# A change to a kernel

A Trainium2 kernel in raw Bass. Each change is traced through the code before it is run; then its result is given, and at the end why.

## The inputs

From the reference program:

~~~python
kernel_name = 'mk_adaln_ffn_d1_seqx_r8_79a960'
_drawn_inputs = setup_inputs
def setup_inputs(seed: int=0):
    np.random.seed(seed)
    _w = jnp.asarray
    def _rec_inputs():
        import jax
        import jax.numpy as jnp
        _rk = jax.random.key(seed)
        x = -7.109e-05 + 0.9999 * jax.random.normal(jax.random.fold_in(_rk, 1), (64, 32, 512), jnp.float32)
        _lenS = 32 - jax.random.randint(jax.random.fold_in(_rk, 7), (64,), 0, max(1, 32 // 4) + 1, jnp.int32)
        _lenS2 = 32 - jax.random.randint(jax.random.fold_in(_rk, 8), (64,), 0, max(1, 32 // 4) + 1, jnp.int32)
        itok_B_0_15 = jax.random.randint(jax.random.fold_in(_rk, 11), (64,), 0, 16, jnp.int32)
        return (x, itok_B_0_15)
    x, itok_B_0_15 = _rec_inputs()
    def _L0_cond_setup():
        import jax, jax.numpy as jnp
        import numpy as np
        NUM_CONDITIONS = 16
        IN_CH = 32
        OUT_CH = 32
        B = 64
        T = 512
        key = jax.random.key(seed)
        k_x, k_w, k_c = jax.random.split(key, 3)
        x = jax.random.normal(k_x, (B, IN_CH, T), dtype=jnp.float32)
        bound = float(np.sqrt(6.0 / IN_CH))
        weights = jax.random.uniform(k_w, (NUM_CONDITIONS, IN_CH, OUT_CH), dtype=jnp.float32, minval=-bound, maxval=bound)
        condition = jax.random.randint(k_c, (B,), 0, NUM_CONDITIONS, dtype=jnp.int64)
        return {'x': x, 'weights': weights, 'condition': condition}
    _L0_cond_all = _L0_cond_setup()
    _L0_cond_in = {k: v for k, v in _L0_cond_all.items() if k in ('weights',)}
    del _L0_cond_all
    def _L0_ffn_setup():
        import jax, jax.numpy as jnp
        import numpy as np
        N_EXPERTS = 28
        TOP_K = 2
        RANK = 8
        LORA_ALPHA = 16
        SCALING = LORA_ALPHA / RANK
        TEMP = 1.0
        key = jax.random.key(seed)
        ks = jax.random.split(key, 5)
        B, S, D_IN, D_OUT = (4, 256, 512, 512)
        x = jax.random.normal(ks[0], (B, S, D_IN), dtype=jnp.float32)
        base_W = jax.random.normal(ks[1], (D_OUT, D_IN), dtype=jnp.float32) * (1.0 / np.sqrt(D_IN))
        gate_W = jax.random.normal(ks[2], (N_EXPERTS, D_IN), dtype=jnp.float32) * (1.0 / np.sqrt(D_IN))
        lora_A = jax.random.normal(ks[3], (N_EXPERTS, RANK, D_IN), dtype=jnp.float32) * (1.0 / np.sqrt(D_IN))
        lora_B = jax.random.normal(ks[4], (N_EXPERTS, D_OUT, RANK), dtype=jnp.float32) * 0.01
        return {'x': x, 'base_W': base_W, 'gate_W': gate_W, 'lora_A': lora_A, 'lora_B': lora_B}
    _L0_ffn_all = _L0_ffn_setup()
    _L0_ffn_in = {k: v for k, v in _L0_ffn_all.items() if k in ('base_W', 'gate_W', 'lora_A', 'lora_B')}
    del _L0_ffn_all
    return {'x': x, 'itok_B_0_15': itok_B_0_15, 'L0_cond_weights': _L0_cond_in['weights'], 'L0_ffn_base_W': _L0_ffn_in['base_W'], 'L0_ffn_gate_W': _L0_ffn_in['gate_W'], 'L0_ffn_lora_A': _L0_ffn_in['lora_A'], 'L0_ffn_lora_B': _L0_ffn_in['lora_B']}
def setup_inputs(seed=0):
    import zlib
    import numpy as np
    out = dict(_drawn_inputs(seed))
    spreads = {}
    factors = {}
    for name, (base, spread) in spreads.items():
        noise = np.random.default_rng([zlib.crc32(name.encode()), seed]).standard_normal(out[name].shape)
        drawn = base * np.exp(spread * noise) if base else spread * noise
        out[name] = jnp.asarray(drawn.astype(out[name].dtype))
    for name, factor in factors.items():
        out[name] = (out[name] * factor).astype(out[name].dtype)
    return out
~~~

## The kernel

This version passes the check below.

~~~python
from contextlib import ExitStack
import concourse.bass as bass
from concourse import mybir
F32 = mybir.dt.float32
F32R = mybir.dt.float32r
I32 = mybir.dt.int32
U32 = mybir.dt.uint32
ALU = mybir.AluOpType
ACT = mybir.ActivationFunctionType
P = 128
TOP8 = 8
SCALING = 16 / 8
AHEAD = 4
def mixed_lora_ffn(nc, x, condition, mix_weights, base_wT, hl_wT, lora_b, out):
    ROWS, T = x.shape
    NUM_COND, C, _ = mix_weights.shape
    ER, D_OUT = lora_b.shape
    E = hl_wT.shape[1] - ER
    RANK = ER // E
    HL = ER + E
    BATCHES = P // C
    GROUPS = ROWS // P
    TC = T // P
    EC = 2
    EK = ER // EC
    XW = T + P
    assert GROUPS % 2 == 0 and T % P == 0 and EK <= P and HL <= 512 and D_OUT <= 512
    x_g = x.rearrange("(g p) t -> g p t", p=P)
    out_g = out.rearrange("(g p) t -> g p t", p=P)
    cond_g = condition.rearrange("(g b) -> g b", b=BATCHES)
    base_v = base_wT.rearrange("(k p) n -> p k n", p=P)
    hl_v = hl_wT.rearrange("(k p) n -> p k n", p=P)
    lora_b_v = lora_b.rearrange("(k p) n -> p k n", p=EK)
    with ExitStack() as ctx:
        def sb(name, shape, dt=F32):
            return ctx.enter_context(nc.sbuf_tensor(name, shape, dt))
        def ps(name, shape):
            return ctx.enter_context(nc.psum_tensor(name, shape, F32))
        def sem(name):
            return ctx.enter_context(nc.semaphore(name))
        xw = sb("xw", [P, GROUPS, XW])
        xw_hi = sb("xw_hi", [P, XW], F32R)
        xw_lo = sb("xw_lo", [P, XW], F32R)
        y_hi = sb("y_hi", [P, TC, P], F32R)
        y_lo = sb("y_lo", [P, TC, P], F32R)
        hl_w = sb("hl_w", [P, TC, HL])
        hl_w_hi = sb("hl_w_hi", [P, TC, HL], F32R)
        hl_w_lo = sb("hl_w_lo", [P, TC, HL], F32R)
        base_w = sb("base_w", [P, TC, D_OUT])
        base_w_hi = sb("base_w_hi", [P, TC, D_OUT], F32R)
        base_w_lo = sb("base_w_lo", [P, TC, D_OUT], F32R)
        lb = sb("lb", [P, EC, D_OUT])
        lb_hi = sb("lb_hi", [P, EC, D_OUT], F32R)
        lb_lo = sb("lb_lo", [P, EC, D_OUT], F32R)
        gated = sb("gated", [P, ER])
        gT_hi = sb("gT_hi", [P, EC, P], F32R)
        gT_lo = sb("gT_lo", [P, EC, P], F32R)
        ident = sb("ident", [P, P])
        expert_i = sb("expert_i", [P, E], I32)
        expert = sb("expert", [P, E])
        logit = sb("logit", [P, E])
        top = sb("top", [P, TOP8])
        top_at = sb("top_at", [P, TOP8], U32)
        top_atf = sb("top_atf", [P, 2])
        ratio = sb("ratio", [P, 1])
        halfsum = sb("halfsum", [P, 1])
        norm = sb("norm", [P, 1])
        second = sb("second", [P, E])
        gate = sb("gate", [P, E])
        result = sb("result", [P, 2, D_OUT])
        yT_ps = ps("yT_ps", [P, TC, P])
        hl_ps = ps("hl_ps", [P, 512])
        gT_ps = ps("gT_ps", [P, EC, 256])
        out_ps = [ps(f"out_ps{i}", [P, D_OUT]) for i in range(2)]
        h_ps = hl_ps[:, 0:ER].rearrange("p (e r) -> p e r", r=RANK)
        blocks_zeroed = sem("blocks_zeroed")
        group_loaded = [sem(f"group_loaded{i}") for i in range(2)]
        hl_w_loaded = sem("hl_w_loaded")
        base_w_loaded = [sem(f"base_w_loaded{k}") for k in range(TC)]
        lb_loaded = sem("lb_loaded")
        hl_w_hi_ready = sem("hl_w_hi_ready")
        hl_w_lo_ready = sem("hl_w_lo_ready")
        base_w_hi_ready = sem("base_w_hi_ready")
        base_w_lo_ready = sem("base_w_lo_ready")
        lb_hi_ready = sem("lb_hi_ready")
        lb_lo_ready = sem("lb_lo_ready")
        ident_zeroed = sem("ident_zeroed")
        ident_ready = sem("ident_ready")
        expert_i_ready = sem("expert_i_ready")
        expert_ready = sem("expert_ready")
        xw_hi_ready = sem("xw_hi_ready")
        xw_lo_ready = sem("xw_lo_ready")
        mixed = sem("mixed")
        y_hi_ready = sem("y_hi_ready")
        y_lo_ready = sem("y_lo_ready")
        hl_done = sem("hl_done")
        logit_ready = sem("logit_ready")
        top_ready = sem("top_ready")
        top_at_ready = sem("top_at_ready")
        top_atf_ready = sem("top_atf_ready")
        ratio_ready = sem("ratio_ready")
        halfsum_ready = sem("halfsum_ready")
        norm_ready = sem("norm_ready")
        second_ready = sem("second_ready")
        gate_ready = sem("gate_ready")
        gated_ready = sem("gated_ready")
        turned = sem("turned")
        gT_hi_ready = sem("gT_hi_ready")
        gT_lo_ready = sem("gT_lo_ready")
        out_done = sem("out_done")
        result_ready = sem("result_ready")
        stored = [sem(f"stored{i}") for i in range(2)]
        LOAD = 16 * (1 + BATCHES)
        PAIRS = (GROUPS - 2) // 2
        block = ctx.enter_context(nc.Block())
        @block.sync
        def _(sp):
            def load(half, odd):
                g = 2 * half + odd
                if not isinstance(half, int) or half > 0:
                    sp.wait_ge(group_loaded[odd], LOAD * half)
                sp.dma_start(xw[:, bass.ds(g, 1), 0:T].rearrange("p a t -> p (a t)"),
                             x_g[bass.ds(g, 1)].rearrange("a p t -> (a p) t")).then_inc(group_loaded[odd], 16)
                if isinstance(half, int) and g == 0:
                    sp.wait_ge(blocks_zeroed, 1)
                for b in range(BATCHES):
                    c = sp.value_load(cond_g[bass.ds(g, 1), b:b + 1], min_val=0, max_val=NUM_COND - 1)
                    sp.dma_start(xw[b * C:(b + 1) * C, bass.ds(g, 1), T + b * C:T + (b + 1) * C]
                                 .rearrange("p a d -> p (a d)"),
                                 mix_weights[bass.ds(c, 1)].rearrange("a c d -> (a c) d")
                                 ).then_inc(group_loaded[odd], 16)
            def store(half, odd):
                g = 2 * half + odd
                sp.wait_ge(result_ready, g + 1)
                sp.dma_start(out_g[bass.ds(g, 1)].rearrange("a p t -> (a p) t"),
                             result[:, odd, :]).then_inc(stored[odd], 16)
            for g in range(AHEAD):
                load(g // 2, g % 2)
            with sp.Fori(0, (GROUPS - AHEAD) // 2) as half:
                load(half + AHEAD // 2, 0)
                store(half, 0)
                load(half + AHEAD // 2, 1)
                store(half, 1)
            for g in range(GROUPS - AHEAD, GROUPS):
                store(g // 2, g % 2)
            for odd in range(2):
                sp.wait_ge(stored[odd], 16 * (GROUPS // 2))
        @block.gpsimd
        def _(pool):
            nc.gpsimd.memset(ident[:], 0.0).then_inc(ident_zeroed, 1)
            nc.gpsimd.iota(expert_i[:], pattern=[[1, E]], base=0, channel_multiplier=0).then_inc(expert_i_ready, 1)
            pool.wait_ge(ident_zeroed, 1)
            nc.gpsimd.affine_select(out=ident[:], in_=ident[:], compare_op=ALU.not_equal, fill=1.0, base=0,
                                    pattern=[[-1, P]], channel_multiplier=1).then_inc(ident_ready, 1)
            pool.wait_ge(expert_i_ready, 1)
            nc.gpsimd.tensor_copy(expert[:], expert_i[:]).then_inc(expert_ready, 1)
            def split_lo(g):
                pool.wait_ge(xw_hi_ready, g + 1)
                if not isinstance(g, int) or g > 0:
                    pool.wait_ge(mixed, g)
                nc.gpsimd.tensor_tensor(xw_lo[:], xw[:, bass.ds(g, 1), :].rearrange("p a t -> p (a t)"),
                                        xw_hi[:].bitcast(F32), ALU.subtract).then_inc(xw_lo_ready, 1)
            split_lo(0)
            with pool.Fori(1, GROUPS) as g:
                split_lo(g)
        @block.scalar
        def _(act):
            act.dma_start(hl_w[:], hl_v).then_inc(hl_w_loaded, 16)
            for k in range(TC):
                act.dma_start(base_w[:, k, :], base_v[:, k, :]).then_inc(base_w_loaded[k], 16)
            act.dma_start(lb[0:EK], lora_b_v).then_inc(lb_loaded, 16)
            def split_hi(half, odd):
                g = 2 * half + odd
                act.wait_ge(group_loaded[odd], LOAD * (half + 1))
                if not isinstance(g, int) or g > 0:
                    act.wait_ge(mixed, g)
                    act.wait_ge(xw_lo_ready, g)
                nc.scalar.copy(xw_hi[:], xw[:, bass.ds(g, 1), :].rearrange("p a t -> p (a t)")
                               ).then_inc(xw_hi_ready, 1)
            def mixed_hi(g):
                act.wait_ge(mixed, g + 1)
                if not isinstance(g, int) or g > 0:
                    act.wait_ge(y_lo_ready, g)
                nc.scalar.copy(y_hi[:], yT_ps[:]).then_inc(y_hi_ready, 1)
            def gate_ratio(g):
                act.wait_ge(top_ready, g + 1)
                if not isinstance(g, int) or g > 0:
                    act.wait_ge(gate_ready, g)
                    act.wait_ge(halfsum_ready, g)
                nc.scalar.activation(ratio[:], top[:, 0:1], ACT.Exp, bias=top[:, 1:2], scale=-1.0
                                     ).then_inc(ratio_ready, 1)
                act.wait_ge(top_at_ready, g + 1)
                nc.scalar.copy(top_atf[:], top_at[:, 0:2]).then_inc(top_atf_ready, 1)
            def turned_hi(g):
                act.wait_ge(turned, g + 1)
                if not isinstance(g, int) or g > 0:
                    act.wait_ge(out_done, g)
                    act.wait_ge(gT_lo_ready, g)
                nc.scalar.copy(gT_hi[0:EK], gT_ps[0:EK, :, 0:P]).then_inc(gT_hi_ready, 1)
            split_hi(0, 0)
            act.wait_ge(hl_w_loaded, 16)
            nc.scalar.copy(hl_w_hi[:], hl_w[:]).then_inc(hl_w_hi_ready, 1)
            mixed_hi(0)
            for k in range(TC):
                act.wait_ge(base_w_loaded[k], 16)
                nc.scalar.copy(base_w_hi[:, k, :], base_w[:, k, :]).then_inc(base_w_hi_ready, 1)
            split_hi(0, 1)
            gate_ratio(0)
            act.wait_ge(lb_loaded, 16)
            nc.scalar.copy(lb_hi[0:EK], lb[0:EK]).then_inc(lb_hi_ready, 1)
            mixed_hi(1)
            def pair(half):
                for odd in (0, 1):
                    g = 2 * half + 1 + odd
                    turned_hi(g - 1)
                    split_hi(half + 1, odd)
                    gate_ratio(g)
                    mixed_hi(g + 1)
            pair(0)
            with act.Fori(1, PAIRS) as half:
                pair(half)
            turned_hi(GROUPS - 2)
            gate_ratio(GROUPS - 1)
            turned_hi(GROUPS - 1)
        @block.vector
        def _(dve):
            nc.vector.memset(xw[:, :, T:XW], 0.0).then_inc(blocks_zeroed, 1)
            def mixed_lo(g):
                dve.wait_ge(y_hi_ready, g + 1)
                nc.vector.tensor_tensor(y_lo[:], yT_ps[:], y_hi[:].bitcast(F32), ALU.subtract
                                        ).then_inc(y_lo_ready, 1)
            def top_two(g):
                dve.wait_ge(hl_done, g + 1)
                nc.vector.tensor_copy(logit[:], hl_ps[:, ER:HL]).then_inc(logit_ready, 1)
                dve.wait_ge(expert_ready, 1)
                dve.wait_ge(logit_ready, g + 1)
                if not isinstance(g, int) or g > 0:
                    dve.wait_ge(ratio_ready, g)
                nc.vector.max(top[:], logit[:]).then_inc(top_ready, 1)
                dve.wait_ge(expert_ready, 1)
                dve.wait_ge(top_ready, g + 1)
                if not isinstance(g, int) or g > 0:
                    dve.wait_ge(top_atf_ready, g)
                nc.vector.max_index(top_at[:], top[:], logit[:]).then_inc(top_at_ready, 1)
            def gating(g):
                dve.wait_ge(ratio_ready, g + 1)
                nc.vector.tensor_scalar(halfsum[:], ratio[:], 1.0, 1.0 / SCALING, ALU.add, ALU.mult
                                        ).then_inc(halfsum_ready, 1)
                dve.wait_ge(top_atf_ready, g + 1)
                nc.vector.tensor_scalar(second[:], expert[:], top_atf[:, 1:2], ratio[:], ALU.is_equal, ALU.mult
                                        ).then_inc(second_ready, 1)
                dve.wait_ge(halfsum_ready, g + 1)
                nc.vector.reciprocal(norm[:], halfsum[:]).then_inc(norm_ready, 1)
                dve.wait_ge(second_ready, g + 1)
                nc.vector.scalar_tensor_tensor(gate[:], expert[:], top_atf[:, 0:1], second[:],
                                               ALU.is_equal, ALU.add).then_inc(gate_ready, 1)
                dve.wait_ge(norm_ready, g + 1)
                dve.wait_ge(gate_ready, g + 1)
                if not isinstance(g, int) or g > 0:
                    dve.wait_ge(turned, g)
                nc.vector.scalar_tensor_tensor(gated[:].rearrange("p (e r) -> p e r", r=RANK), h_ps, norm[:, 0:1],
                                               gate[:].unsqueeze(2).broadcast_to([P, E, RANK]),
                                               ALU.mult, ALU.mult).then_inc(gated_ready, 1)
            def turned_lo(g):
                dve.wait_ge(gT_hi_ready, g + 1)
                if not isinstance(g, int) or g > 0:
                    dve.wait_ge(out_done, g)
                nc.vector.tensor_tensor(gT_lo[0:EK], gT_ps[0:EK, :, 0:P], gT_hi[0:EK].bitcast(F32), ALU.subtract
                                        ).then_inc(gT_lo_ready, 1)
            def finish(half, odd):
                g = 2 * half + odd
                dve.wait_ge(out_done, g + 1)
                if not isinstance(half, int) or half > 0:
                    dve.wait_ge(stored[odd], 16 * half)
                nc.vector.tensor_tensor(result[:, odd, :], out_ps[odd][:],
                                        xw[:, bass.ds(g, 1), 0:T].rearrange("p a t -> p (a t)"), ALU.add
                                        ).then_inc(result_ready, 1)
            dve.wait_ge(hl_w_hi_ready, 1)
            nc.vector.tensor_tensor(hl_w_lo[:], hl_w[:], hl_w_hi[:].bitcast(F32), ALU.subtract
                                    ).then_inc(hl_w_lo_ready, 1)
            mixed_lo(0)
            for k in range(TC):
                dve.wait_ge(base_w_hi_ready, k + 1)
                nc.vector.tensor_tensor(base_w_lo[:, k, :], base_w[:, k, :], base_w_hi[:, k, :].bitcast(F32),
                                        ALU.subtract).then_inc(base_w_lo_ready, 1)
            top_two(0)
            gating(0)
            dve.wait_ge(lb_hi_ready, 1)
            nc.vector.tensor_tensor(lb_lo[0:EK], lb[0:EK], lb_hi[0:EK].bitcast(F32), ALU.subtract
                                    ).then_inc(lb_lo_ready, 1)
            mixed_lo(1)
            def pair(half):
                for odd in (0, 1):
                    g = 2 * half + 1 + odd
                    turned_lo(g - 1)
                    top_two(g)
                    gating(g)
                    mixed_lo(g + 1)
                    finish(half, odd)
            pair(0)
            with dve.Fori(1, PAIRS) as half:
                pair(half)
            turned_lo(GROUPS - 2)
            top_two(GROUPS - 1)
            gating(GROUPS - 1)
            turned_lo(GROUPS - 1)
            finish(GROUPS // 2 - 1, 0)
            finish(GROUPS // 2 - 1, 1)
        @block.tensor
        def _(pe):
            def three(dst, hi, lo, w_hi, w_lo, start, stop):
                nc.tensor.matmul(dst, hi, w_hi, start=start, stop=False)
                nc.tensor.matmul(dst, hi, w_lo, start=False, stop=False)
                return nc.tensor.matmul(dst, lo, w_hi, start=False, stop=stop)
            def mix(g):
                pe.wait_ge(xw_hi_ready, g + 1)
                pe.wait_ge(xw_lo_ready, g + 1)
                if not isinstance(g, int) or g > 0:
                    pe.wait_ge(y_hi_ready, g)
                    pe.wait_ge(y_lo_ready, g)
                for k in range(TC):
                    last = three(yT_ps[:, k, :], xw_hi[:, k * P:(k + 1) * P], xw_lo[:, k * P:(k + 1) * P],
                                 xw_hi[:, T:XW], xw_lo[:, T:XW], start=True, stop=True)
                last.then_inc(mixed, 1)
            def project(g):
                if isinstance(g, int) and g == 0:
                    pe.wait_ge(hl_w_hi_ready, 1)
                    pe.wait_ge(hl_w_lo_ready, 1)
                pe.wait_ge(y_hi_ready, g + 1)
                if not isinstance(g, int) or g > 0:
                    pe.wait_ge(gated_ready, g)
                for k in range(TC):
                    nc.tensor.matmul(hl_ps[:, 0:HL], y_hi[:, k, :], hl_w_hi[:, k, :], start=(k == 0), stop=False)
                    nc.tensor.matmul(hl_ps[:, 0:HL], y_hi[:, k, :], hl_w_lo[:, k, :], start=False, stop=False)
                pe.wait_ge(y_lo_ready, g + 1)
                for k in range(TC):
                    last = nc.tensor.matmul(hl_ps[:, 0:HL], y_lo[:, k, :], hl_w_hi[:, k, :], start=False,
                                            stop=(k == TC - 1))
                last.then_inc(hl_done, 1)
            def base(g, bank, k0, k1):
                if k0 == 0 and (not isinstance(g, int) or g > 1):
                    pe.wait_ge(result_ready, g - 1)
                for k in range(k0, k1):
                    if isinstance(g, int) and g == 0:
                        pe.wait_ge(base_w_hi_ready, k + 1)
                        pe.wait_ge(base_w_lo_ready, k + 1)
                    three(out_ps[bank][:], y_hi[:, k, :], y_lo[:, k, :], base_w_hi[:, k, :], base_w_lo[:, k, :],
                          start=(k == 0), stop=False)
            def turn(g):
                if isinstance(g, int) and g == 0:
                    pe.wait_ge(ident_ready, 1)
                pe.wait_ge(gated_ready, g + 1)
                if not isinstance(g, int) or g > 0:
                    pe.wait_ge(gT_hi_ready, g)
                    pe.wait_ge(gT_lo_ready, g)
                for h in range(EC):
                    last = nc.tensor.transpose(gT_ps[0:EK, h, 0:P], gated[:, h * EK:(h + 1) * EK], ident[:])
                last.then_inc(turned, 1)
            def lora(g, bank):
                if isinstance(g, int) and g == 0:
                    pe.wait_ge(lb_hi_ready, 1)
                    pe.wait_ge(lb_lo_ready, 1)
                pe.wait_ge(gT_hi_ready, g + 1)
                pe.wait_ge(gT_lo_ready, g + 1)
                for h in range(EC):
                    last = three(out_ps[bank][:], gT_hi[0:EK, h, :], gT_lo[0:EK, h, :], lb_hi[0:EK, h, :],
                                 lb_lo[0:EK, h, :], start=False, stop=(h == EC - 1))
                last.then_inc(out_done, 1)
            mix(0)
            project(0)
            base(0, 0, 0, TC)
            mix(1)
            def pair(half):
                for odd in (0, 1):
                    g = 2 * half + 1 + odd
                    turn(g - 1)
                    project(g)
                    base(g, 1 - odd, 0, TC)
                    mix(g + 1)
                    lora(g - 1, odd)
            pair(0)
            with pe.Fori(1, PAIRS) as half:
                pair(half)
            last_g = GROUPS - 1
            turn(last_g - 1)
            project(last_g)
            base(last_g, 1, 0, TC // 2)
            lora(last_g - 1, 0)
            turn(last_g)
            base(last_g, 1, TC // 2, TC)
            lora(last_g, 1)
def kernel(x, itok_B_0_15, L0_cond_weights, L0_ffn_base_W, L0_ffn_gate_W, L0_ffn_lora_A, L0_ffn_lora_B):
    import numpy as np
    import concourse.bacc as bacc
    from concourse.bass_utils import run_bass_kernel_spmd
    B, C, T = x.shape
    E, R, _ = L0_ffn_lora_A.shape
    D_OUT = L0_ffn_base_W.shape[0]
    lora_aT = np.asarray(L0_ffn_lora_A).reshape(E * R, T).T
    arrays = {
        "x": np.ascontiguousarray(np.asarray(x).reshape(B * C, T)),
        "condition": np.ascontiguousarray(itok_B_0_15),
        "mix_weights": np.ascontiguousarray(L0_cond_weights),
        "base_wT": np.ascontiguousarray(np.asarray(L0_ffn_base_W).T),
        "hl_wT": np.ascontiguousarray(np.concatenate([lora_aT, np.asarray(L0_ffn_gate_W).T], axis=1)),
        "lora_b": np.ascontiguousarray(np.asarray(L0_ffn_lora_B).transpose(0, 2, 1).reshape(E * R, D_OUT)),
    }
    nc = bacc.Bacc("TRN2", target_bir_lowering=False, num_devices=1)
    args = [nc.dram_tensor(name, a.shape, mybir.dt.from_np(a.dtype), kind="ExternalInput").ap()
            for name, a in arrays.items()]
    out = nc.dram_tensor("out", (B * C, D_OUT), F32, kind="ExternalOutput").ap()
    mixed_lora_ffn(nc, *args, out)
    r = run_bass_kernel_spmd(nc, [arrays], core_ids=[0])
    return r.results[0]["out"].reshape(B, C, D_OUT)
~~~

## The check

Each version is built for the chip and then run in the instruction-level simulator with its race detector on. The run must end, and the outputs must be finite and agree with the reference within bounds. A version can fail by a data race, a semaphore race, a deadlock, NaN or inf, wrong values, a read of memory that it has not written, or a refusal by the build. The simulator fills memory that was never written with NaN and refuses most reads of bytes that still belong to an earlier tile.

## Change 1, to the kernel above

~~~diff
--- before.py
+++ after.py
@@ -11,9 +11,9 @@
 TOP8 = 8
 SCALING = 16 / 8
 AHEAD = 4
-def mixed_lora_ffn(nc, x, condition, mix_weights, base_wT, hl_wT, lora_b, out):
+def mixed_lora_ffn(nc, x, row_condition, mix_weights, base_wT, hl_wT, lora_b, out):
     ROWS, T = x.shape
-    NUM_COND, C, _ = mix_weights.shape
+    C = mix_weights.shape[1]
     ER, D_OUT = lora_b.shape
     E = hl_wT.shape[1] - ER
     RANK = ER // E
@@ -23,11 +23,10 @@
     TC = T // P
     EC = 2
     EK = ER // EC
-    XW = T + P
     assert GROUPS % 2 == 0 and T % P == 0 and EK <= P and HL <= 512 and D_OUT <= 512
     x_g = x.rearrange("(g p) t -> g p t", p=P)
     out_g = out.rearrange("(g p) t -> g p t", p=P)
-    cond_g = condition.rearrange("(g b) -> g b", b=BATCHES)
+    mix_rows = mix_weights.rearrange("n c d -> (n c) d")
     base_v = base_wT.rearrange("(k p) n -> p k n", p=P)
     hl_v = hl_wT.rearrange("(k p) n -> p k n", p=P)
     lora_b_v = lora_b.rearrange("(k p) n -> p k n", p=EK)
@@ -38,9 +37,14 @@
             return ctx.enter_context(nc.psum_tensor(name, shape, F32))
         def sem(name):
             return ctx.enter_context(nc.semaphore(name))
-        xw = sb("xw", [P, GROUPS, XW])
-        xw_hi = sb("xw_hi", [P, XW], F32R)
-        xw_lo = sb("xw_lo", [P, XW], F32R)
+        x_all = sb("x_all", [P, GROUPS, T])
+        mix_all = sb("mix_all", [P, GROUPS, C])
+        x_now = sb("x_now", [P, T])
+        blocks = sb("blocks", [P, P])
+        row_cond = sb("row_cond", [P, GROUPS], I32)
+        row = sb("row", [P, GROUPS], I32)
+        channel = sb("channel", [P, GROUPS], I32)
+        mix_row = sb("mix_row", [P, GROUPS], U32)
         y_hi = sb("y_hi", [P, TC, P], F32R)
         y_lo = sb("y_lo", [P, TC, P], F32R)
         hl_w = sb("hl_w", [P, TC, HL])
@@ -74,7 +78,12 @@
         out_ps = [ps(f"out_ps{i}", [P, D_OUT]) for i in range(2)]
         h_ps = hl_ps[:, 0:ER].rearrange("p (e r) -> p e r", r=RANK)
         blocks_zeroed = sem("blocks_zeroed")
-        group_loaded = [sem(f"group_loaded{i}") for i in range(2)]
+        x_loaded = [sem(f"x_loaded{i}") for i in range(2)]
+        row_cond_loaded = sem("row_cond_loaded")
+        row_ready = sem("row_ready")
+        channel_ready = sem("channel_ready")
+        mix_row_ready = sem("mix_row_ready")
+        mix_gathered = [sem(f"mix_gathered{g}") for g in range(GROUPS)]
         hl_w_loaded = sem("hl_w_loaded")
         base_w_loaded = [sem(f"base_w_loaded{k}") for k in range(TC)]
         lb_loaded = sem("lb_loaded")
@@ -88,8 +97,8 @@
         ident_ready = sem("ident_ready")
         expert_i_ready = sem("expert_i_ready")
         expert_ready = sem("expert_ready")
-        xw_hi_ready = sem("xw_hi_ready")
-        xw_lo_ready = sem("xw_lo_ready")
+        x_staged = sem("x_staged")
+        blocks_placed = sem("blocks_placed")
         mixed = sem("mixed")
         y_hi_ready = sem("y_hi_ready")
         y_lo_ready = sem("y_lo_ready")
@@ -110,7 +119,6 @@
         out_done = sem("out_done")
         result_ready = sem("result_ready")
         stored = [sem(f"stored{i}") for i in range(2)]
-        LOAD = 16 * (1 + BATCHES)
         PAIRS = (GROUPS - 2) // 2
         block = ctx.enter_context(nc.Block())
         @block.sync
@@ -118,22 +126,15 @@
             def load(half, odd):
                 g = 2 * half + odd
                 if not isinstance(half, int) or half > 0:
-                    sp.wait_ge(group_loaded[odd], LOAD * half)
-                sp.dma_start(xw[:, bass.ds(g, 1), 0:T].rearrange("p a t -> p (a t)"),
-                             x_g[bass.ds(g, 1)].rearrange("a p t -> (a p) t")).then_inc(group_loaded[odd], 16)
-                if isinstance(half, int) and g == 0:
-                    sp.wait_ge(blocks_zeroed, 1)
-                for b in range(BATCHES):
-                    c = sp.value_load(cond_g[bass.ds(g, 1), b:b + 1], min_val=0, max_val=NUM_COND - 1)
-                    sp.dma_start(xw[b * C:(b + 1) * C, bass.ds(g, 1), T + b * C:T + (b + 1) * C]
-                                 .rearrange("p a d -> p (a d)"),
-                                 mix_weights[bass.ds(c, 1)].rearrange("a c d -> (a c) d")
-                                 ).then_inc(group_loaded[odd], 16)
+                    sp.wait_ge(x_loaded[odd], 16 * half)
+                sp.dma_start(x_all[:, bass.ds(g, 1), :].rearrange("p a t -> p (a t)"),
+                             x_g[bass.ds(g, 1)].rearrange("a p t -> (a p) t")).then_inc(x_loaded[odd], 16)
             def store(half, odd):
                 g = 2 * half + odd
                 sp.wait_ge(result_ready, g + 1)
                 sp.dma_start(out_g[bass.ds(g, 1)].rearrange("a p t -> (a p) t"),
                              result[:, odd, :]).then_inc(stored[odd], 16)
+            sp.dma_start(row_cond[:], row_condition).then_inc(row_cond_loaded, 16)
             for g in range(AHEAD):
                 load(g // 2, g % 2)
             with sp.Fori(0, (GROUPS - AHEAD) // 2) as half:
@@ -147,36 +148,53 @@
                 sp.wait_ge(stored[odd], 16 * (GROUPS // 2))
         @block.gpsimd
         def _(pool):
+            nc.gpsimd.iota(row[:], pattern=[[0, GROUPS]], base=0, channel_multiplier=1).then_inc(row_ready, 1)
+            nc.gpsimd.iota(expert_i[:], pattern=[[1, E]], base=0, channel_multiplier=0).then_inc(expert_i_ready, 1)
             nc.gpsimd.memset(ident[:], 0.0).then_inc(ident_zeroed, 1)
-            nc.gpsimd.iota(expert_i[:], pattern=[[1, E]], base=0, channel_multiplier=0).then_inc(expert_i_ready, 1)
+            pool.wait_ge(mix_row_ready, 1)
+            def gather(g):
+                nc.gpsimd.indirect_dma_start(
+                    out=mix_all[:, g, :], out_offset=None, in_=mix_rows,
+                    in_offset=bass.IndirectOffsetOnAxis(ap=mix_row[:, g:g + 1], axis=0),
+                ).then_inc(mix_gathered[g], 16)
+            def place(g):
+                if isinstance(g, int) and g == 0:
+                    pool.wait_ge(blocks_zeroed, 1)
+                else:
+                    pool.wait_ge(mixed, g)
+                for b in range(BATCHES):
+                    last = nc.gpsimd.tensor_copy(
+                        blocks[b * C:(b + 1) * C, b * C:(b + 1) * C],
+                        mix_all[b * C:(b + 1) * C, bass.ds(g, 1), :].rearrange("p a d -> p (a d)"))
+                last.then_inc(blocks_placed, 1)
+            gather(0)
+            gather(1)
+            pool.wait_ge(mix_gathered[0], 16)
+            place(0)
             pool.wait_ge(ident_zeroed, 1)
             nc.gpsimd.affine_select(out=ident[:], in_=ident[:], compare_op=ALU.not_equal, fill=1.0, base=0,
                                     pattern=[[-1, P]], channel_multiplier=1).then_inc(ident_ready, 1)
             pool.wait_ge(expert_i_ready, 1)
             nc.gpsimd.tensor_copy(expert[:], expert_i[:]).then_inc(expert_ready, 1)
-            def split_lo(g):
-                pool.wait_ge(xw_hi_ready, g + 1)
-                if not isinstance(g, int) or g > 0:
-                    pool.wait_ge(mixed, g)
-                nc.gpsimd.tensor_tensor(xw_lo[:], xw[:, bass.ds(g, 1), :].rearrange("p a t -> p (a t)"),
-                                        xw_hi[:].bitcast(F32), ALU.subtract).then_inc(xw_lo_ready, 1)
-            split_lo(0)
+            for g in range(2, GROUPS):
+                gather(g)
+            for g in range(1, GROUPS):
+                pool.wait_ge(mix_gathered[g], 16)
             with pool.Fori(1, GROUPS) as g:
-                split_lo(g)
+                place(g)
         @block.scalar
         def _(act):
             act.dma_start(hl_w[:], hl_v).then_inc(hl_w_loaded, 16)
             for k in range(TC):
                 act.dma_start(base_w[:, k, :], base_v[:, k, :]).then_inc(base_w_loaded[k], 16)
             act.dma_start(lb[0:EK], lora_b_v).then_inc(lb_loaded, 16)
-            def split_hi(half, odd):
+            def stage_x(half, odd):
                 g = 2 * half + odd
-                act.wait_ge(group_loaded[odd], LOAD * (half + 1))
+                act.wait_ge(x_loaded[odd], 16 * (half + 1))
                 if not isinstance(g, int) or g > 0:
                     act.wait_ge(mixed, g)
-                    act.wait_ge(xw_lo_ready, g)
-                nc.scalar.copy(xw_hi[:], xw[:, bass.ds(g, 1), :].rearrange("p a t -> p (a t)")
-                               ).then_inc(xw_hi_ready, 1)
+                nc.scalar.copy(x_now[:], x_all[:, bass.ds(g, 1), :].rearrange("p a t -> p (a t)")
+                               ).then_inc(x_staged, 1)
             def mixed_hi(g):
                 act.wait_ge(mixed, g + 1)
                 if not isinstance(g, int) or g > 0:
@@ -197,14 +215,14 @@
                     act.wait_ge(out_done, g)
                     act.wait_ge(gT_lo_ready, g)
                 nc.scalar.copy(gT_hi[0:EK], gT_ps[0:EK, :, 0:P]).then_inc(gT_hi_ready, 1)
-            split_hi(0, 0)
+            stage_x(0, 0)
             act.wait_ge(hl_w_loaded, 16)
             nc.scalar.copy(hl_w_hi[:], hl_w[:]).then_inc(hl_w_hi_ready, 1)
             mixed_hi(0)
             for k in range(TC):
                 act.wait_ge(base_w_loaded[k], 16)
                 nc.scalar.copy(base_w_hi[:, k, :], base_w[:, k, :]).then_inc(base_w_hi_ready, 1)
-            split_hi(0, 1)
+            stage_x(0, 1)
             gate_ratio(0)
             act.wait_ge(lb_loaded, 16)
             nc.scalar.copy(lb_hi[0:EK], lb[0:EK]).then_inc(lb_hi_ready, 1)
@@ -213,7 +231,7 @@
                 for odd in (0, 1):
                     g = 2 * half + 1 + odd
                     turned_hi(g - 1)
-                    split_hi(half + 1, odd)
+                    stage_x(half + 1, odd)
                     gate_ratio(g)
                     mixed_hi(g + 1)
             pair(0)
@@ -224,7 +242,13 @@
             turned_hi(GROUPS - 1)
         @block.vector
         def _(dve):
-            nc.vector.memset(xw[:, :, T:XW], 0.0).then_inc(blocks_zeroed, 1)
+            nc.vector.memset(blocks[:], 0.0).then_inc(blocks_zeroed, 1)
+            dve.wait_ge(row_ready, 1)
+            nc.vector.tensor_single_scalar(channel[:], row[:], C - 1, ALU.bitwise_and).then_inc(channel_ready, 1)
+            dve.wait_ge(channel_ready, 1)
+            dve.wait_ge(row_cond_loaded, 16)
+            nc.vector.scalar_tensor_tensor(mix_row[:], row_cond[:], float(C), channel[:], ALU.mult, ALU.add
+                                           ).then_inc(mix_row_ready, 1)
             def mixed_lo(g):
                 dve.wait_ge(y_hi_ready, g + 1)
                 nc.vector.tensor_tensor(y_lo[:], yT_ps[:], y_hi[:].bitcast(F32), ALU.subtract
@@ -273,7 +297,7 @@
                 if not isinstance(half, int) or half > 0:
                     dve.wait_ge(stored[odd], 16 * half)
                 nc.vector.tensor_tensor(result[:, odd, :], out_ps[odd][:],
-                                        xw[:, bass.ds(g, 1), 0:T].rearrange("p a t -> p (a t)"), ALU.add
+                                        x_all[:, bass.ds(g, 1), :].rearrange("p a t -> p (a t)"), ALU.add
                                         ).then_inc(result_ready, 1)
             dve.wait_ge(hl_w_hi_ready, 1)
             nc.vector.tensor_tensor(hl_w_lo[:], hl_w[:], hl_w_hi[:].bitcast(F32), ALU.subtract
@@ -313,14 +337,14 @@
                 nc.tensor.matmul(dst, hi, w_lo, start=False, stop=False)
                 return nc.tensor.matmul(dst, lo, w_hi, start=False, stop=stop)
             def mix(g):
-                pe.wait_ge(xw_hi_ready, g + 1)
-                pe.wait_ge(xw_lo_ready, g + 1)
+                pe.wait_ge(x_staged, g + 1)
+                pe.wait_ge(blocks_placed, g + 1)
                 if not isinstance(g, int) or g > 0:
                     pe.wait_ge(y_hi_ready, g)
                     pe.wait_ge(y_lo_ready, g)
                 for k in range(TC):
-                    last = three(yT_ps[:, k, :], xw_hi[:, k * P:(k + 1) * P], xw_lo[:, k * P:(k + 1) * P],
-                                 xw_hi[:, T:XW], xw_lo[:, T:XW], start=True, stop=True)
+                    last = nc.tensor.matmul(yT_ps[:, k, :], x_now[:, k * P:(k + 1) * P], blocks[:],
+                                            start=True, stop=True)
                 last.then_inc(mixed, 1)
             def project(g):
                 if isinstance(g, int) and g == 0:
@@ -399,7 +423,7 @@
     lora_aT = np.asarray(L0_ffn_lora_A).reshape(E * R, T).T
     arrays = {
         "x": np.ascontiguousarray(np.asarray(x).reshape(B * C, T)),
-        "condition": np.ascontiguousarray(itok_B_0_15),
+        "row_condition": np.ascontiguousarray(np.repeat(np.asarray(itok_B_0_15), C).reshape(-1, P).T),
         "mix_weights": np.ascontiguousarray(L0_cond_weights),
         "base_wT": np.ascontiguousarray(np.asarray(L0_ffn_base_W).T),
         "hl_wT": np.ascontiguousarray(np.concatenate([lora_aT, np.asarray(L0_ffn_gate_W).T], axis=1)),
~~~

### Trace

1. Hunks in order.
   - Signature: `condition` becomes `row_condition`, and `NUM_COND`, `XW` and `cond_g` go. `mix_rows` is a [512, 32] DRAM view.
   - SBUF: `xw`, `xw_hi`, `xw_lo` go. `x_all`, `mix_all`, `x_now`, `blocks`, `row_cond`, `row`, `channel`, `mix_row` come.
   - Semaphores: `group_loaded`, `xw_hi_ready`, `xw_lo_ready` go. `x_loaded[2]`, `row_cond_loaded`, `row_ready`, `channel_ready`, `mix_row_ready`, `mix_gathered[16]`, `x_staged`, `blocks_placed` come.
   - Sync: one x load per group, plus the `row_cond` load.
   - Pool: iotas, 16 gathers, and `place` (four block copies per group) instead of `split_lo`.
   - Scalar: `stage_x` replaces `split_hi`.
   - Vector: memset of `blocks`, two integer instructions, and `finish` reads `x_all`.
   - Tensor: `mix` is one fp32 matmul per k.
   - Host: repeated and transposed conditions.

2. Sizes. ROWS = 2048, GROUPS = 16, C = 32, BATCHES = 4, T = 512, TC = 4, ER = 224, E = 28, HL = 252, EK = 112. Removed per partition: 40960 + 2·2560 = 46080 bytes. Added: 32768 + 2048 + 2048 + 512 + 4·64 = 37632 bytes. Use falls. The semaphores come to well under 100.

3. Are stale names left? `XW` occurred in the tile declarations, the memset and `mix`, and all of them are rewritten. `NUM_COND` was used only in the removed `value_load`. The `arrays` keys keep the positional order of the function, so `args` match.

4. Index values. `np.repeat(cond, 32).reshape(-1, 128).T` has shape [128, 16], with element [p, g] = cond[4g + p//32]. `row[p, g]` = p, from `channel_multiplier=1` and pattern step 0. `channel` = p & 31. `mix_row` = cond·32 + p%32, at most 15·32 + 31 = 511, inside 512 rows. The Trainium skill gives bitwise ops as exact on raw bits and fp32 arithmetic as exact below 2^24. For p = 70, g = 3 the row is cond[14]·32 + 6, which is input channel 6 of batch 14, as wanted. The U32 output holds small non-negative integers.

5. Writers of the index operands. `row` is written by Pool's first instruction, and Vector has `dve.wait_ge(row_ready, 1)`. `channel` is read after `channel_ready`, a needed same-engine wait, and it is present. `row_cond` is read after `row_cond_loaded` reaches 16, from a single DMA. Pool reads `mix_row` only past `pool.wait_ge(mix_row_ready, 1)`.

6. Gathers. `mix_all[:, g, :]` is [128, 32] and the offset AP is [128, 1] on axis 0 of a whole DRAM view. Indirect DMA is issued from gpsimd, where it belongs. Each gather has its own semaphore, so sixteen in flight cannot fill each other's count. The destinations are disjoint. `place(0)` follows `wait_ge(mix_gathered[0], 16)`. Before the loop, `for g in range(1, GROUPS)` waits for all fifteen others, including gather 1. A middle trip such as place(9) reads columns covered by that wait.

7. Does the block matrix match the old one? Copy b takes partitions 32b..32b+31 of `mix_all` into columns 32b..32b+31 of the same partitions. Off-diagonal columns stay at the zero of the memset, since no later copy touches them. Start partitions are 0, 32, 64, 96, both operands in SBUF and both fp32. Dynamic `bass.ds(g, 1)` on this engine picks only the free axis.

8. Only `last.then_inc(blocks_placed, 1)` signals four copies. Can Tensor read block 0 before its copy finishes? Copy b works on Q7 cores 2b and 2b+1, and the next instruction does not wait for other cores. The Trainium skill's GPSIMD page says, however, that an instruction completes only when all eight cores are done, idle cores still sending a dummy request, and each core takes the queue in FIFO order. The fourth copy's completion therefore has cores 0 to 5 past their earlier copies. The four copies read nothing that another of them writes, so the stale-read warning about consecutive Pool instructions has nothing to act on. A checker that demanded a separate signal per copy would be the remaining exposure.

9. Reuse of `blocks`. place(g) for g ≥ 1 waits `mixed >= g`, which is raised by the last matmul of mix(g−1). Matmuls complete in program order, so all four reads are over. place(0) waits `blocks_zeroed`. mix(g) waits `blocks_placed >= g+1`. At g = 1: mixed 1, then placed 2. At g = 15: mixed 15, then placed 16. The memset of `blocks` reaches Tensor through Pool's wait.

10. Reuse of `x_now`. `stage_x` waits `mixed >= g` and `x_loaded[odd] >= 16·(half+1)`. At g = 0: 16. At g = 1: x_loaded[1] at 16 and mixed 1. For pair(3), odd 0, it stages g = 8: x_loaded[0] at 80 and mixed 8. For pair(6), odd 1, it stages g = 15: x_loaded[1] at 128, the total of eight loads. The removed `xw_lo_ready` wait guarded Pool's read of `xw_hi`, and no such reader exists now. Only Tensor reads `x_now`.

11. Semaphore race on `x_loaded`? `load` waits for `16 * half` before the next increment on the same semaphore, so one DMA per semaphore is in flight. The first load of each parity needs no wait. In the loop, half + 2 runs 2..7, waiting for 32..112. This closes.

12. `finish` reads `x_all` with no direct load wait. It waits `out_done >= g+1`, and Tensor reached lora(g) after mix(g), which waited `x_staged >= g+1`, which followed `x_loaded`. The chain covers that group's bytes.

13. Matmul legality and meaning. `x_now[:, k*P:(k+1)*P]` is stationary and `blocks[:]` moving, both F32, K = 128, N = 128, output in PSUM. The result is x-chunk transposed times blocks, [time, (b, d)], the same layout as before. Four `start=True` groups share the `yT_ps` bank at disjoint columns, each complete in one instruction. A later start clears bits, not data, and nothing accumulates afterwards. Precision is that of a full fp32 product, in place of a three-term split.

14. `yT_ps` access. mix(g) still waits `y_hi_ready >= g` and `y_lo_ready >= g`. Scalar's `mixed_hi` waits mixed g+1, and Vector's read follows `y_hi_ready`. `y_hi` is overwritten only after mixed g+1, which lies after base(g−1) in Tensor order. The other PSUM banks keep their waits.

15. Deadlock at start? Pool issues the iota of `row` without waiting. Vector memsets, waits `row_ready`, then `row_cond_loaded`, the first Sync DMA, and raises `mix_row_ready`. Pool gathers and places group 0. Scalar stages x 0, and Tensor mixes. Pool then makes `ident` and `expert` after waits already issued for, so turn(0) and top_two(0) are served. gathers 2..15 depend only on `mix_row`. place(1) needs mixed 1, from mix(0). Tensor's mix(1) needs x_staged 2, which Scalar raises before `gate_ratio(0)` and after base weight copies with no dependence on mix(1). No cycle appears. At the end, place(15) waits mixed 15, from mix(14).

16. Integer builder forms: `tensor_single_scalar` with `C - 1` and `bitwise_and` on I32 in and out is a raw-bit op with an integer immediate. The multiply-add uses arithmetic ops only, so the two kinds are not combined. The Trainium skill does not say how the builder encodes the immediate, and that is a small residual.

17. Weighing. No fault was found. The riskiest new access is Tensor's read of `blocks` under one signal for four Pool copies, closed by `last.then_inc(blocks_placed, 1)` with in-order cores and all-core completion. Next are the integer immediate and the indirect gather's operand form. The forecast is a pass.

Verdict before the run: it passes the check (chance of passing: 86 in 100).

### Result

The version failed with a data race.

~~~text
RaceCondition: Serialization hazard (Pool instruction with Q7 core 2 reading SBUF partitions 32-47 then Pool instruction with Q7 core 0 reading SBUF partitions 32-47): the earlier instruction completes at semaphore $108 >= 16 and engine Pool has only waited for $108 >= 0 when the current instruction issues; two Q7 cores both reading, or both writing, the same 16 SBUF partitions at the same time can corrupt data and hang the Pool engine (seen on trn2 hardware). Make the Pool engine wait for the earlier instruction's completion before it issues the current one.
Earlier instruction:
I-137 :  PL DMACopy out=[dt.float32@mix_all_set+32:[[512, 128], [1, 32]]] in=[dt.float32@mix_weights_set:[[32, 512], [1, 32]], dt.uint32@mix_row_set+1:[[16, 128], [1, 1]], R[Pool_last_index_135]] queue=qPoolDynamic mode=Copy oob_is_err=True cce_op=AluOpType.bypass single_packet=False ant_dge_precooked=False  update:S[mix_gathered1]+=16
Current instruction:
I-141 :  PL TensorCopy out=[dt.float32@blocks_set+4128:[[128, 32], [1, 32]]] in=[dt.float32@mix_all_set+16384:[[512, 32], [1, 32]]] 
~~~

## Trying a fix

The earlier line writes `mix_all_set+32` from `mix_row_set+1`: `gather(1)`, pending on `mix_gathered1`. The current line writes `blocks_set+4128`, 32·128+32, from `mix_all_set+16384`, 32·512: copy b = 1 of `place(0)`. Cores count from the start partition, so core 0 reads partitions 32-47 there and core 2 reads them in the gather. The added `place(0)` waits only for `mix_gathered[0]`. Step 8's cores 2b and 2b+1 are wrong. Copies against the memset, iotas, `affine_select`, the `expert` copy and later gathers carry the same conflict, in either order. Every full-partition Pool instruction must finish before the first offset copy. Moving `place(0)` behind all of them, with completion waits, covers both directions; one wait for gather 1 would not.

~~~diff
--- before.py
+++ after.py
@@ -170,6 +170,4 @@
             gather(0)
             gather(1)
-            pool.wait_ge(mix_gathered[0], 16)
-            place(0)
             pool.wait_ge(ident_zeroed, 1)
             nc.gpsimd.affine_select(out=ident[:], in_=ident[:], compare_op=ALU.not_equal, fill=1.0, base=0,
@@ -179,6 +177,10 @@
             for g in range(2, GROUPS):
                 gather(g)
-            for g in range(1, GROUPS):
+            for g in range(GROUPS):
                 pool.wait_ge(mix_gathered[g], 16)
+            pool.wait_ge(row_ready, 1)
+            pool.wait_ge(ident_ready, 1)
+            pool.wait_ge(expert_ready, 1)
+            place(0)
             with pool.Fori(1, GROUPS) as g:
                 place(g)
~~~

Sixteen gathers, both iotas, the memset, `affine_select` and the `expert` copy finish before any block copy. Afterwards only cores 0 and 1 work, each on its own partitions. None of the new waits depends on `mixed`, so no deadlock should arise, and no tile or semaphore is added. The remaining risk is a hidden objection to one signal for four copies, or to the integer instructions' values. A pass is likely. Chance of passing: 80 in 100.

The patched version passed the check.

The pass confirms that the core conflict is gone; the patched version was not run on a chip. It cures the fault and gives up the overlap of `place(0)` with gathers 1 to 15, `affine_select` and the `expert` copy. The separate waits were not tested alone, and `row_ready` was already covered through `mix_row_ready`, so "iotas" holds for `expert_i` alone. "waits only for" is false: `place(0)` also waits `blocks_zeroed`.

## Why change 1 failed

The deciding rule is the message's: no two Q7 cores may both read, or both write, the same 16 partitions at once. Disjoint bytes do not lift it, so no data dependence asks for the wait. A chip is exposed too: the message says such overlap can corrupt data and hang Pool, seen on trn2. In the kernel before change 1, Pool's operands were all full height.

The trace in hindsight. Step 8 took the core map for start 0 and applied it to operands starting at 32, 64 and 96. Its conclusion, that the fourth copy's completion covers the three earlier ones, does not depend on that map: each copy has 32 partitions and uses cores 0 and 1, each core takes its instructions in order, and completion needs all eight. It says nothing about `gather(1)`. Its test asked only whether a copy reads what another writes.

Step 6 checked `mix_gathered[0]` for data, and never asked what `gather(1)` still does while `place(0)` runs. Step 17 then found no fault and looked for the risk in Tensor's read of `blocks`, not in Pool's own sequence. The slice `mix_all[b * C:(b + 1) * C, ...]` beside the 128-row `mix_row[:, g:g + 1]` shows the mismatch.

In the failing version the full-height `affine_select` and `gather(2)` also follow `place(0)` with no wait on `blocks_placed`. The patched version issues both before `place(0)`. The fix's "must finish before the first offset copy" is stricter than the rule: a full-height instruction may also come after the copies, once Pool has waited on `blocks_placed`. The sizes and trips recounted in steps 2, 10 and 11 hold.

To carry over. When a change gives Pool instructions different start partitions, map each operand that the Q7 cores read or write (of gathers like these, the full-height `mix_row`) to cores from its own start, and check that Pool has waited for the earlier instruction wherever different cores both read, or both write, the same 16 partitions, even if the bytes differ.
